# A change to a kernel

A Trainium2 kernel in raw Bass. Each change is traced through the code before it is run; then its result is given, and at the end why.

## The inputs

From the reference program:

~~~python
kernel_name = 'mk_adj_preln_d2_adj_r2_410171'
_drawn_inputs = setup_inputs
def setup_inputs(seed: int=0):
    np.random.seed(seed)
    _w = jnp.asarray
    def _rec_inputs():
        import jax
        import jax.numpy as jnp
        _gk = jax.random.key(seed)
        x = -0.0003929 + 0.9999 * jax.random.normal(jax.random.fold_in(_gk, 1), (8, 1024, 256), jnp.float32)
        _a = jax.random.bernoulli(jax.random.fold_in(_gk, 2), 0.00195312, (8, 1024, 1024))
        _a = jnp.logical_or(_a, jnp.swapaxes(_a, -1, -2))
        _a = jnp.logical_or(_a, jnp.eye(1024, dtype=bool))
        _af = _a.astype(jnp.float32)
        _af = _af * jax.random.uniform(jax.random.fold_in(_gk, 3), (8, 1024, 1024), jnp.float32, 0.05, 1)
        adj = _af
        return (x, adj)
    x, adj = _rec_inputs()
    def _L0_gnn_setup():
        import jax, jax.numpy as jnp
        import numpy as np
        B, N, C_IN, C_OUT = (8, 2048, 256, 256)
        key = jax.random.key(seed)
        k1, k2, k3, k4 = jax.random.split(key, 4)
        node_features = jax.random.normal(k1, (B, N, C_IN), dtype=jnp.float32)
        adj_matrix = jax.random.uniform(k2, (B, N, N), dtype=jnp.float32)
        W = jax.random.normal(k3, (C_IN, C_OUT), dtype=jnp.float32) / np.sqrt(C_IN)
        b = jax.random.normal(k4, (C_OUT,), dtype=jnp.float32) * 0.01
        return {'node_features': node_features, 'adj_matrix': adj_matrix, 'W': W, 'b': b}
    _L0_gnn_all = _L0_gnn_setup()
    _L0_gnn_in = {k: v for k, v in _L0_gnn_all.items() if k in ('W', 'b')}
    del _L0_gnn_all
    def _L1_gnn_setup():
        import jax, jax.numpy as jnp
        import numpy as np
        B, N, D = (8, 1024, 256)
        key = jax.random.key(seed)
        ks = jax.random.split(key, 8)
        scale = 0.5 / np.sqrt(D)
        x = jax.random.normal(ks[0], (B, N, D), dtype=jnp.float32)
        adj = jax.random.uniform(ks[1], (B, N, N), dtype=jnp.float32)
        Wq_w = jax.random.normal(ks[2], (D, D), dtype=jnp.float32) * scale
        Wk_w = jax.random.normal(ks[3], (D, D), dtype=jnp.float32) * scale
        Wv_w = jax.random.normal(ks[4], (D, D), dtype=jnp.float32) * scale
        Wq_b = jnp.zeros((D,), dtype=jnp.float32)
        Wk_b = jnp.zeros((D,), dtype=jnp.float32)
        Wv_b = jnp.zeros((D,), dtype=jnp.float32)
        return {'x': x, 'adj': adj, 'Wq_w': Wq_w, 'Wq_b': Wq_b, 'Wk_w': Wk_w, 'Wk_b': Wk_b, 'Wv_w': Wv_w, 'Wv_b': Wv_b}
    _L1_gnn_all = _L1_gnn_setup()
    _L1_gnn_in = {k: v for k, v in _L1_gnn_all.items() if k in ('Wq_w', 'Wq_b', 'Wk_w', 'Wk_b', 'Wv_w', 'Wv_b')}
    del _L1_gnn_all
    return {'x': x, 'adj': adj, 'L0_gnn_W': _L0_gnn_in['W'], 'L0_gnn_b': _L0_gnn_in['b'], 'L1_gnn_Wq_w': _L1_gnn_in['Wq_w'], 'L1_gnn_Wq_b': _L1_gnn_in['Wq_b'], 'L1_gnn_Wk_w': _L1_gnn_in['Wk_w'], 'L1_gnn_Wk_b': _L1_gnn_in['Wk_b'], 'L1_gnn_Wv_w': _L1_gnn_in['Wv_w'], 'L1_gnn_Wv_b': _L1_gnn_in['Wv_b']}
def setup_inputs(seed=0):
    import zlib
    import numpy as np
    out = dict(_drawn_inputs(seed))
    spreads = {'L1_gnn_Wq_b': (0.0, 0.1), 'L1_gnn_Wk_b': (0.0, 0.8), 'L1_gnn_Wv_b': (0.0, 0.1)}
    factors = {'L0_gnn_b': 6.888}
    for name, (base, spread) in spreads.items():
        noise = np.random.default_rng([zlib.crc32(name.encode()), seed]).standard_normal(out[name].shape)
        drawn = base * np.exp(spread * noise) if base else spread * noise
        out[name] = jnp.asarray(drawn.astype(out[name].dtype))
    for name, factor in factors.items():
        out[name] = (out[name] * factor).astype(out[name].dtype)
    return out
~~~

## The kernel

This version passes the check below. Parts that the changes do not touch are left out, as marked.

~~~python
import concourse.bass as bass
from concourse import mybir
from contextlib import ExitStack
F32 = mybir.dt.float32
F32R = mybir.dt.float32r
ALU = mybir.AluOpType
ACT = mybir.ActivationFunctionType
P = 128
EPS = 1e-5
AHEAD, LEAD = 4, 2
RING = 16 + AHEAD
HALVES = 6
SIDE = {(6, 1): ("y", 1, 0), (6, 3): ("y", 1, 1), (8, 1): ("h", 1, 0), (8, 3): ("h", 1, 1),
        (9, 3): ("v", 1, 0), (10, 3): ("v", 1, 1), (11, 2): ("z", 1, 0), (12, 1): ("z", 1, 1),
        (12, 3): ("v", 1, 2), (13, 2): ("v", 1, 3), (14, 1): ("y", 1, 2), (14, 3): ("y", 1, 3),
        (0, 2): ("h", 0, 2), (1, 1): ("h", 0, 3), (1, 3): ("z", 0, 2), (2, 2): ("z", 0, 3),
        (3, 1): ("v", 0, 4), (4, 1): ("v", 0, 5), (4, 3): ("v", 0, 6), (5, 2): ("v", 0, 7)}
SUMS = {1: [(1, 1)], 3: [(1, 2)], 4: [(1, 3)], 6: [(1, 4), (1, 5)], 8: [(1, 6)], 10: [(1, 7)], 14: [(2, 0)]}
H0 = {9: (2, 0), 10: (2, 1), 11: (2, 2), 12: (2, 3), 14: (2, 4), 0: (1, 5), 2: (1, 6), 3: (1, 7)}
XB = {11: (2, 0), 13: (2, 1), 1: (1, 2), 5: (1, 3)}
X1B = {8: (1, 0), 9: (1, 1), 0: (0, 2), 2: (0, 3)}
STATS = {3: (0, 2), 4: (2, 4), 8: (4, 6), 10: (6, 8)}
def build(nc, x, adj, w0, b0, wq, bq, wk, bk, wv, bv, out):
    B, N, C = x.shape
    CH = C // P
    Q = 512
    NC = N // Q
    KT = N // P
    QT = Q // P
    TILES = NC * KT
    VW = C + 2
    assert (CH, NC, KT, QT, TILES) == (2, 2, 8, 4, 16)
    G, R, W = 4, 32, Q // 4
    adj_v = adj.rearrange("b (c q k r) (h g w) -> b c h g r (q k) w", c=NC, q=G, k=QT, r=R, h=NC, g=G)
    nat_v = adj.rearrange("b (c g k r) m -> b c k g r m", c=NC, g=G, k=QT, r=R)
    x_v = x.rearrange("b (c g k r) d -> b c g r k d", c=NC, g=G, k=QT, r=R)
    out_v = out.rearrange("b (c g k r) d -> b c g r k d", c=NC, g=G, k=QT, r=R)
    LOAD = 16 * G
    with ExitStack() as ctx:
        def sb(name, shape, dt=F32):
            return ctx.enter_context(nc.sbuf_tensor(name, shape, dt))
        def ps(name, shape):
            return ctx.enter_context(nc.psum_tensor(name, shape, F32))
        def sem(name):
            return ctx.enter_context(nc.semaphore(name))
        rows = sb("rows", [P, 2, G * QT, W])
        nat = sb("nat", [P, 2, N])
        a_t = sb("a_t", [P, RING, Q])
        hi = sb("hi", [P, 4, Q], F32R)
        lo = sb("lo", [P, 4, Q], F32R)
# ... lines 51 to 56 left out
        rsum = sb("rsum", [P, KT])
        rinv0 = sb("rinv0", [P, QT])
# ... lines 59 to 77 left out
        nm1 = sb("nm1", [P, 2, 2])
        rstd1 = sb("rstd1", [P, 2, 2])
        nmr1 = sb("nmr1", [P, 2, 2])
        pad = sb("pad", [P, 1])
        ident = sb("ident", [P, P])
        ones = sb("ones", [P, P])
        ones_r = sb("ones_r", [P, P], F32R)
        sums = sb("sums", [P, Q])
        mhalf = sb("mhalf", [P, QT])
        w_hi = sb("w_hi", [P, CH, C], F32R)
        w_lo = sb("w_lo", [P, CH, C], F32R)
        m_hi = sb("m_hi", [P, CH, C], F32R)
        m_lo = sb("m_lo", [P, CH, C], F32R)
        wv_hi = sb("wv_hi", [P, CH, VW], F32R)
# ... lines 92 to 94 left out
        bqk = sb("bqk", [P, 2, CH])
# ... lines 96 to 98 left out
        w_f = xs[:, 16:18, :]
        wq_f = xs[:, 18:20, :]
        wk_f = xs[:, 20:22, :]
        wv_f = xs[:, 22:24, :]
        bank_t = ps("bank_t", [P, Q])
        bank_s = ps("bank_s", [P, Q])
        agg = ps("agg", [P, CH, Q])
        att = ps("att", [P, QT, Q])
        rows_in = [sem(f"rows_in{h}") for h in range(2)]
        nat_in = [sem(f"nat_in{u}") for u in range(2)]
        x_got = [sem(f"x_got{c}") for c in range(NC)]
        weights_in = sem("weights_in")
        biases_in = sem("biases_in")
        stored = sem("stored")
        ident_zero = sem("ident_zero")
        ident_ready = sem("ident_ready")
        ones_ready = sem("ones_ready")
        sums_done = sem("sums_done")
        sums_ready = sem("sums_ready")
        sums_turned = sem("sums_turned")
        bprod_ready = sem("bprod_ready")
        setup_pe = sem("setup_pe")
        setup_dve = sem("setup_dve")
        w_ready = sem("w_ready")
        weights_ready = sem("weights_ready")
        ah_done = sem("ah_done")
# ... lines 125 to 133 left out
        rsum_ready = sem("rsum_ready")
# ... lines 135 to 146 left out
        rinv0_ready = sem("rinv0_ready")
        ht_lo_ready = sem("ht_lo_ready")
        z_lo_ready = sem("z_lo_ready")
# ... lines 150 to 168 left out
        def nth(per, batch, n, by=1):
            return max((batch * per + n + 1) * by, 0)
        def x_tile(a, r):
            return (2 * a + r // QT) % HALVES * QT + r % QT
        def side_at(b, t, pos):
            if (t, pos) not in SIDE:
                return None
            kind, later, n = SIDE[(t, pos)]
            return (kind, b + later, n) if b + later < B else None
        def weight_buf(b, t):
            return t % 4 if b == B - 1 else t % 2
        def adj_buf(n):
            return n % 4 if n < TILES else 2 + n % 2
        def score_bank(b, t):
            return (bank_s[:, :], agg[:, 0], agg[:, 1])[t % 3] if b == B - 1 else bank_s[:, :]
        def side_bank(kind, n, x):
            if n > 0 or x >= (2 if kind in ("h", "z") else QT):
                return bank_t[:, :]
            return {"y": (bank_s[:, :], bank_t[:, :], att[:, 0], att[:, 1]),
                    "h": (bank_s[:, :], bank_t[:, :]),
                    "z": (att[:, 0], att[:, 1]),
                    "v": (att[:, 2], att[:, 3], bank_s[:, :], bank_t[:, :])}[kind][x]
        block = ctx.enter_context(nc.Block())
        @block.sync
        def _(sp):
            def load_rows(chunk):
                a, c, h = chunk // 4, chunk // 2 % 2, chunk % 2
                if chunk > 1:
                    sp.wait_ge(a_t_ready, 4 * (chunk - 1))
                for g in (0, 2, 1, 3):
                    sp.dma_start(rows[R * g:R * g + R, h], adj_v[a, c, h, g]).then_inc(rows_in[h], 16)
            def load_nat(a, k):
                unit = KT * a + k - QT
                if unit > 1:
                    sp.wait_ge(rsum_ready, unit - 1)
                for g in (0, 2, 1, 3):
                    sp.dma_start(nat[R * g:R * g + R, unit % 2],
                                 nat_v[a, k // QT, k % QT, g]).then_inc(nat_in[unit % 2], 16)
            def load_x(a, c):
                s = x_tile(a, QT * c)
                if 2 * a + c >= HALVES:
                    sp.wait_ge(stored, (2 * a + c - HALVES + 1) * LOAD)
                elif a == 2:
                    sp.wait_ge(setup_pe, 1)
                    sp.wait_ge(w_ready, 1)
                for g in (0, 2, 1, 3):
                    sp.dma_start(xs[R * g:R * g + R, s:s + QT], x_v[a, c, g]).then_inc(x_got[c], 16)
            def store(a, c):
                s = x_tile(a, QT * c)
                sp.wait_ge(out_ready, nth(NC, a, c, QT))
                for g in (0, 2, 1, 3):
                    sp.dma_start(out_v[a, c, g], xs[R * g:R * g + R, s:s + QT]).then_inc(stored, 16)
            for g in range(2):
                sp.dma_start(xs[R * g:R * g + R, 0:QT], x_v[0, 0, g]).then_inc(x_got[0], 16)
            for g in range(2):
                sp.dma_start(rows[R * g:R * g + R, 0], adj_v[0, 0, 0, g]).then_inc(rows_in[0], 16)
            for g in range(2):
                sp.dma_start(xs[R * g:R * g + R, QT:2 * QT], x_v[0, 1, g]).then_inc(x_got[1], 16)
            for g in range(2):
                sp.dma_start(rows[R * g:R * g + R, 1], adj_v[0, 0, 1, g]).then_inc(rows_in[1], 16)
            sp.dma_start(b0_all[:, :], b0.rearrange("(a d) -> a d", a=1)
                         .to_broadcast([P, C])).then_inc(biases_in, 16)
            sp.dma_start(bv_all[:, :], bv.rearrange("(a d) -> a d", a=1)
                         .to_broadcast([P, C])).then_inc(biases_in, 16)
            with nc.allow_non_contiguous_dma(reason="two vectors of 256 down the partitions"):
                sp.dma_start(bqk[:, 0], bq.rearrange("(t p) -> p t", p=P)).then_inc(biases_in, 16)
                sp.dma_start(bqk[:, 1], bk.rearrange("(t p) -> p t", p=P)).then_inc(biases_in, 16)
            for dst, src in ((w_f, w0), (wq_f, wq), (wk_f, wk), (wv_f, wv)):
                sp.dma_start(dst, src.rearrange("(t p) d -> p t d", p=P)).then_inc(weights_in, 16)
            load_rows(2)
            load_rows(3)
            load_nat(0, 4)
            load_nat(0, 5)
            load_x(1, 0)
            load_rows(4)
            load_x(1, 1)
            load_nat(0, 6)
            load_nat(0, 7)
            load_rows(5)
            load_nat(1, 0)
            load_nat(1, 1)
            load_rows(6)
            load_nat(1, 2)
# ... lines 252 to 268 left out
            for part in range(2):
                sp.wait_ge(out_ready, nth(NC, B - 1, 0, QT) + 2 * part + 2)
                for g in range(2):
                    sp.dma_start(out_v[B - 1, 1, g][:, 2 * part:2 * part + 2],
                                 xs[R * g:R * g + R, s + 2 * part:s + 2 * part + 2]).then_inc(stored, 16)
            sp.wait_ge(stored, nth(NC, B - 1, 0, LOAD) + 2 * LOAD)
        @block.gpsimd
        def _(pool):
            def rstd_x(a, c):
                pool.wait_ge(st0_ready, nth(NC, a, c))
                pool.wait_ge(h0_hi_ready, nth(KT, a - 1, QT * c + QT - 1))
                pool.tensor_tensor(rstd0[:, c], ve0[:, c], mhalf[:, 0:QT], ALU.pow).then_inc(pow0, 1)
                pool.wait_ge(pow0, nth(NC, a, c))
                pool.tensor_tensor(nmr0[:, c], nm0[:, c], rstd0[:, c], ALU.mult).then_inc(ln0_ready, 1)
            def rstd_x1(a, n):
                pool.wait_ge(st1_ready, nth(4, a, n))
                pool.tensor_tensor(rstd1[:, n % 2], ve1[:, n % 2], mhalf[:, 0:2],
                                   ALU.pow).then_inc(pow1, 1)
                pool.wait_ge(pow1, nth(4, a, n))
                pool.tensor_tensor(nmr1[:, n % 2], nm1[:, n % 2], rstd1[:, n % 2],
                                   ALU.mult).then_inc(ln1_ready, 1)
            def adj_lo(n):
                pool.wait_ge(a_hi_ready, n + 1)
                pool.tensor_tensor(lo[:, adj_buf(n)], a_t[:, n % RING], hi[:, adj_buf(n)],
                                   ALU.subtract).then_inc(a_lo_ready, 1)
            def add_b0(a, pair):
                s = x_tile(a, 2 * pair)
                pool.wait_ge(biases_in, 4 * 16)
                pool.wait_ge(h0_ready, nth(KT, a, 2 * pair + 1))
                pool.tensor_tensor(xs[:, s:s + 2], xs[:, s:s + 2],
                                   b0_all[:, None, :].to_broadcast([P, 2, C]),
                                   ALU.add).then_inc(xb_ready, 1)
            def add_bv(a, pair):
                s = x_tile(a, 2 * pair)
                pool.wait_ge(h1_ready, nth(KT, a, 2 * pair + 1))
                pool.tensor_tensor(xs[:, s:s + 2], xs[:, s:s + 2],
                                   bv_all[:, None, :].to_broadcast([P, 2, C]),
                                   ALU.add).then_inc(x1b_ready, 1)
            pool.memset(ident[:, :], 0.0).then_inc(ident_zero, 1)
            pool.memset(mhalf[:, :], -0.5)
            pool.wait_ge(ident_zero, 1)
            pool.affine_select(out=ident[:, :], in_=ident[:, :], compare_op=ALU.not_equal,
                               fill=1.0, base=0, pattern=[[-1, P]],
                               channel_multiplier=1).then_inc(ident_ready, 1)
            pool.wait_ge(ident_ready, 1)
            rstd_x(0, 0)
            adj_lo(0)
# ... lines 316 to 344 left out
            for b in range(B):
                for t in range(TILES):
                    if t in (7, 15) and b + 1 < B:
                        rstd_x1(b + 1, 1 if t == 7 else 3)
                    w = weight_buf(b, t)
                    pool.wait_ge(p_hi_ready, nth(TILES, b, t))
                    pool.tensor_tensor(lo[:, w], pf[:, t % 2], hi[:, w],
                                       ALU.subtract).then_inc(p_lo_ready, 1)
# ... lines 353 to 364 left out
        def _(act):
            def h0_relu(a, r):
                c, s = r // QT, x_tile(a, r)
                act.wait_ge(ln0_ready, nth(NC, a, c))
                act.wait_ge(h0_ready, nth(KT, a, r - 2))
                act.activation(hf[:, r % 2], xs[:, s], ACT.Relu,
                               bias=nmr0[:, c, r % QT:r % QT + 1],
                               scale=rstd0[:, c, r % QT:r % QT + 1]).then_inc(hf_ready, 1)
                act.wait_ge(ah_done, nth(TILES, a - 1, KT + r))
                act.activation(h0_hi[:, r], xs[:, s], ACT.Relu,
                               bias=nmr0[:, c, r % QT:r % QT + 1],
                               scale=rstd0[:, c, r % QT:r % QT + 1]).then_inc(h0_hi_ready, 1)
            def row_sums(a, k):
                unit = KT * a + k - QT
                act.wait_ge(nat_in[unit % 2], (unit // 2 + 1) * LOAD)
                act.wait_ge(rinv0_ready, nth(NC, a - 1, k // QT))
                act.activation(nat[:, unit % 2], nat[:, unit % 2], ACT.Copy,
                               accum_out=rsum[:, k:k + 1]).then_inc(rsum_ready, 1)
            def adj_hi(n):
                act.wait_ge(a_t_ready, n + 1)
                act.wait_ge(ah_done, max(n - 3, 0) if n < TILES else n - 1)
                act.activation(hi[:, adj_buf(n)], a_t[:, n % RING], ACT.Copy).then_inc(a_hi_ready, 1)
            def g_split(a, c):
                act.wait_ge(ah_done, nth(TILES, a, KT * c + KT - 1))
                for k in range(CH):
                    act.activation(g_hi[:, k], agg[:, k], ACT.Copy).then_inc(g_hi_ready, 1)
            def h1_relu(a, n):
                act.wait_ge(ln1_ready, nth(4, a, n))
                if n % 2 == 0:
                    act.wait_ge(ht_done, nth(4, a, n - 1))
                for k in range(2):
                    act.activation(h1[:, 2 * (n % 2) + k], xs[:, x_tile(a, 2 * n + k)], ACT.Relu,
                                   bias=nmr1[:, n % 2, k:k + 1],
                                   scale=rstd1[:, n % 2, k:k + 1]).then_inc(h1_ready, 1)
            def side_hi(side):
                if side is None or side[0] == "y":
                    return
                kind, a, n = side
                bank = side_bank(*side)
                cols = slice(Q * (n // 2), Q * (n // 2) + Q)
                if kind == "h":
                    act.wait_ge(ht_done, nth(4, a, n))
                    act.activation(ht_hi[:, n % 2, cols], bank, ACT.Copy).then_inc(ht_hi_ready, 1)
                elif kind == "z":
                    act.wait_ge(z_done, nth(4, a, n))
                    act.activation(z_hi[:, n % 2, cols], bank, ACT.Identity,
                                   bias=bz[:, n % 2:n % 2 + 1]).then_inc(z_hi_ready, 1)
                else:
                    act.wait_ge(v_done, nth(KT, a, n))
                    act.activation(v_hi[:, n, 0:C], bank[:, 0:C], ACT.Copy).then_inc(v_hi_ready, 1)
            for g in range(2, G):
                act.dma_start(xs[R * g:R * g + R, 0:QT], x_v[0, 0, g]).then_inc(x_got[0], 16)
            for g in range(2, G):
                act.dma_start(rows[R * g:R * g + R, 0], adj_v[0, 0, 0, g]).then_inc(rows_in[0], 16)
            for g in range(2, G):
                act.dma_start(xs[R * g:R * g + R, QT:2 * QT], x_v[0, 1, g]).then_inc(x_got[1], 16)
            for g in range(2, G):
                act.dma_start(rows[R * g:R * g + R, 1], adj_v[0, 0, 1, g]).then_inc(rows_in[1], 16)
            for n in range(KT):
                h0_relu(0, n)
                adj_hi(n)
            adj_hi(8)
            adj_hi(9)
            g_split(0, 0)
            act.wait_ge(sums_done, 1)
            act.activation(sums[:, :], bank_s[:, :], ACT.Copy).then_inc(sums_ready, 1)
            adj_hi(10)
            adj_hi(11)
            row_sums(0, 4)
            row_sums(0, 5)
            h1_relu(0, 0)
            adj_hi(12)
            adj_hi(13)
            h1_relu(0, 1)
            adj_hi(14)
            side_hi(("h", 0, 0))
            side_hi(("h", 0, 1))
            adj_hi(15)
            row_sums(0, 6)
            row_sums(0, 7)
            h0_relu(1, 0)
            side_hi(("z", 0, 0))
            side_hi(("z", 0, 1))
            h0_relu(1, 1)
            adj_hi(16)
            g_split(0, 1)
            for r in range(QT):
                side_hi(("v", 0, r))
            adj_hi(17)
            h0_relu(1, 2)
            h0_relu(1, 3)
            h1_relu(0, 2)
            h1_relu(0, 3)
# ... lines 458 to 461 left out
            for b in range(B):
                for t in range(TILES):
# ... lines 464 to 475 left out
                    act.wait_ge(p_ready, nth(TILES, b, t))
                    act.activation(hi[:, w], pf[:, t % 2], ACT.Copy).then_inc(p_hi_ready, 1)
                    n = TILES * (b + 1) + t + AHEAD
                    if n < TILES * B:
# ... lines 480 to 495 left out
        def _(dve):
            def h0_split(a, r):
                dve.wait_ge(hf_ready, nth(KT, a, r))
                dve.wait_ge(h0_hi_ready, nth(KT, a, r))
                dve.tensor_tensor(h0_lo[:, r], hf[:, r % 2], h0_hi[:, r],
                                  ALU.subtract).then_inc(h0_ready, 1)
            def stats_x(a, r0, r1):
                dve.wait_ge(x_got[r0 // QT], nth(1, a, 0, LOAD))
                for r in range(r0, r1):
                    dve.bn_stats(st0[:, r % QT], xs[:, x_tile(a, r)]).then_inc(bn0, 1)
                if r1 % QT:
                    return
                c = r0 // QT
                dve.wait_ge(bn0, nth(KT, a, r1 - 1))
                dve.memset(pad[:, :], 0.0)
                for r in range(QT):
                    dve.bn_aggr(mv0[:, c, r], st0[:, r]).then_inc(mv0_ready, 1)
                dve.wait_ge(ln0_ready, nth(NC, a - 1, c))
                dve.wait_ge(mv0_ready, nth(KT, a, QT * c + QT - 1))
                dve.tensor_scalar(ve0[:, c], mv0[:, c, :, 1], EPS, None, ALU.add)
                dve.tensor_scalar(nm0[:, c], mv0[:, c, :, 0], -1.0, None, ALU.mult).then_inc(st0_ready, 1)
            def transpose_tile(n):
                if n % QT == 0:
                    dve.wait_ge(rows_in[n // QT % 2], (n // QT // 2 + 1) * LOAD)
                cols = slice(R * (n % QT), R * (n % QT) + R)
                dve.transpose(a_t[:, n % RING].rearrange("p (k q r) -> p k q r", k=QT, q=G),
                              rows[:, n // QT % 2, :, cols].rearrange("p (q k) r -> p k q r", q=G),
                              ).then_inc(a_t_ready, 1)
            def g_rest(a, c):
                for k in range(CH):
                    dve.wait_ge(g_hi_ready, nth(4, a, 2 * c + k))
                    dve.tensor_tensor(g_lo[:, k], agg[:, k], g_hi[:, k],
                                      ALU.subtract).then_inc(g_lo_ready, 1)
            def invert_sums(a, c):
                if a > 0 or c > 0:
                    dve.wait_ge(rsum_ready, nth(KT, a, QT * c + QT - 1 - QT))
                    dve.reciprocal(rinv0[:, :], rsum[:, QT * c:QT * c + QT]).then_inc(rinv0_ready, 1)
                else:
                    dve.wait_ge(sums_turned, 1)
                    dve.reciprocal(rinv0[:, :], bank_t[:, 0:QT]).then_inc(rinv0_ready, 1)
            def layer0_end(a, n):
                bank = side_bank("y", a, n)
                dve.wait_ge(y_done, nth(4, a, n))
                dve.wait_ge(rinv0_ready, nth(NC, a, n // 2))
                dve.wait_ge(xb_ready, nth(4, a, n))
                for k in range(2):
                    r = 2 * n + k
                    s = x_tile(a, r)
                    ins = dve.scalar_tensor_tensor(xs[:, s], bank[:, C * k:C * k + C],
                                                   rinv0[:, r % QT:r % QT + 1], xs[:, s],
                                                   ALU.mult, ALU.add)
                ins.then_inc(x1_ready, 1)
                dve.wait_ge(x1_ready, nth(4, a, n))
                for k in range(2):
                    dve.bn_stats(st1[:, k], xs[:, x_tile(a, 2 * n + k)]).then_inc(bn1, 1)
                dve.wait_ge(bn1, nth(KT, a, 2 * n + 1))
                dve.memset(pad[:, :], 0.0)
                for k in range(2):
                    dve.bn_aggr(mv1[:, n % 2, k], st1[:, k]).then_inc(mv1_ready, 1)
                dve.wait_ge(mv1_ready, nth(KT, a, 2 * n + 1))
                dve.tensor_scalar(ve1[:, n % 2], mv1[:, n % 2, :, 1], EPS, None, ALU.add)
                dve.tensor_scalar(nm1[:, n % 2], mv1[:, n % 2, :, 0], -1.0, None,
                                  ALU.mult).then_inc(st1_ready, 1)
            def side_lo(side):
# ... lines 560 to 570 left out
                elif kind == "z":
                    dve.wait_ge(z_hi_ready, nth(4, a, n))
                    dve.scalar_tensor_tensor(z_lo[:, n % 2, cols], bank, bz[:, n % 2:n % 2 + 1],
                                             z_hi[:, n % 2, cols], ALU.add,
                                             ALU.subtract).then_inc(z_lo_ready, 1)
                else:
                    dve.wait_ge(v_hi_ready, nth(KT, a, n))
# ... lines 578 to 581 left out
            def output(a, c):
                dve.wait_ge(pv_done, nth(TILES, a, KT * c + KT - 1))
                dve.wait_ge(x1b_ready, nth(4, a, 2 * c + 1))
                dve.reciprocal(rinv1[:, :], att[:, :, C]).then_inc(rinv1_ready, 1)
                dve.wait_ge(rinv1_ready, nth(NC, a, c))
                for r in range(QT):
                    s = x_tile(a, QT * c + r)
                    dve.scalar_tensor_tensor(xs[:, s], att[:, r, 0:C], rinv1[:, r:r + 1],
                                             xs[:, s], ALU.mult, ALU.add).then_inc(out_ready, 1)
            def output_last():
                a, c = B - 1, NC - 1
                dve.wait_ge(x1b_ready, nth(4, a, 3))
                for r in range(QT):
                    s = x_tile(a, QT * c + r)
                    dve.wait_ge(last_row, r + 1)
                    dve.reciprocal(rinv1[:, r:r + 1], att[:, r, C:C + 1]).then_inc(rinv1_ready, 1)
                    dve.wait_ge(rinv1_ready, nth(NC, a, c - 1) + r + 1)
                    dve.scalar_tensor_tensor(xs[:, s], att[:, r, 0:C], rinv1[:, r:r + 1],
                                             xs[:, s], ALU.mult, ALU.add).then_inc(out_ready, 1)
            links = [0]
            def link(ins):
                links[0] += 1
                ins.then_inc(setup_dve, 1)
                dve.wait_ge(setup_dve, links[0])
            def split_w():
                dve.wait_ge(biases_in, 4 * 16)
                dve.wait_ge(weights_in, 4 * 16)
                dve.tensor_tensor(bprod[:, :], bqk[:, 0], bqk[:, 1], ALU.mult).then_inc(bprod_ready, 1)
                link(dve.tensor_copy(w_hi[:, :, :], w_f))
                dve.tensor_tensor(w_lo[:, :, :], w_f, w_hi[:, :, :], ALU.subtract).then_inc(w_ready, 1)
            def split_products(k):
                dve.wait_ge(setup_pe, 1)
                dve.tensor_copy(m_hi[:, k], att[:, k, 0:C])
                link(dve.tensor_copy(wv_hi[:, k, 0:C + 1], att[:, CH + k, 0:C + 1]))
                dve.tensor_tensor(m_lo[:, k], att[:, k, 0:C], m_hi[:, k], ALU.subtract)
                dve.tensor_tensor(wv_lo[:, k, 0:C + 1], att[:, CH + k, 0:C + 1],
                                  wv_hi[:, k, 0:C + 1], ALU.subtract)
                if k:
                    link(dve.tensor_copy(bz[:, :], att[:, 0, C:C + CH]))
                    dve.tensor_copy(s0[:, :], att[:, 0, C + CH:C + CH + 1]).then_inc(weights_ready, 1)
                    dve.wait_ge(weights_ready, 1)
            dve.memset(ones[:, :], 1.0)
            dve.memset(ones_r[:, :].bitcast(F32), 1.0).then_inc(ones_ready, 1)
            dve.memset(v_hi[:, :, C:VW].bitcast(F32), 1.0)
            dve.memset(wv_hi[:, :, C + 1:VW].bitcast(F32), 0.0)
            dve.memset(wv_lo[:, :, C + 1:VW].bitcast(F32), 0.0)
            stats_x(0, 0, 4)
            transpose_tile(0)
            transpose_tile(1)
            h0_split(0, 0)
            transpose_tile(2)
            stats_x(0, 4, 8)
            h0_split(0, 1)
            for r in range(2, 7):
                transpose_tile(r + 1)
                h0_split(0, r)
            h0_split(0, 7)
            split_w()
            transpose_tile(8)
            transpose_tile(9)
            g_rest(0, 0)
            transpose_tile(10)
            transpose_tile(11)
            split_products(0)
            invert_sums(0, 0)
            layer0_end(0, 0)
            transpose_tile(12)
            layer0_end(0, 1)
            split_products(1)
            transpose_tile(13)
            stats_x(1, 0, 4)
            transpose_tile(14)
            side_lo(("h", 0, 0))
            side_lo(("h", 0, 1))
            transpose_tile(15)
# ... lines 657 to 701 left out
        def _(pe):
            def three(dst, l_hi, l_lo, r_hi, r_lo, start, stop):
                n = r_lo.shape[-1]
                pe.matmul(dst, l_hi, r_hi, start=start, stop=False)
                pe.matmul(dst[:, 0:n], l_hi, r_lo, start=False, stop=False)
                return pe.matmul(dst, l_lo, r_hi, start=False, stop=stop)
            def weight_products():
                pe.wait_ge(bprod_ready, 1)
                pe.wait_ge(biases_in, 4 * 16)
                pe.wait_ge(weights_in, 4 * 16)
                for k in range(CH):
                    ch = slice(P * k, P * k + P)
                    for o in range(CH):
                        pe.matmul(att[:, k, 0:C], wk_f[:, o, ch], wq_f[:, o, :],
                                  start=(o == 0), stop=(o == CH - 1))
                    for o in range(CH):
                        pe.transpose(att[:, CH + k, P * o:P * o + P], wv_f[:, o, ch], ident[:, :])
                    for o in range(CH):
                        pe.matmul(att[:, CH + k, C:C + 1], wk_f[:, o, ch], bqk[:, 0, o:o + 1],
                                  start=(o == 0), stop=(o == CH - 1))
                for k in range(CH):
                    for o in range(CH):
                        pe.matmul(att[:, 0, C + k:C + k + 1], wq_f[:, o, P * k:P * k + P],
                                  bqk[:, 1, o:o + 1], start=(o == 0), stop=(o == CH - 1))
                for o in range(CH):
                    mm = pe.matmul(att[:, 0, C + CH:C + CH + 1], ones[:, :], bprod[:, o:o + 1],
                                   start=(o == 0), stop=(o == CH - 1))
                mm.then_inc(setup_pe, 1)
            def sum_rows(n):
                pe.matmul(bank_s[:, :], ones_r[:, :], hi[:, adj_buf(n)], start=(n == 0), stop=False)
                return pe.matmul(bank_s[:, :], ones_r[:, :], lo[:, adj_buf(n)], start=False,
                                 stop=(n == KT - 1))
            def turn_sums():
                pe.wait_ge(sums_ready, 1)
                for k in range(QT):
                    mm = pe.matmul(bank_t[:, k:k + 1], sums[0:1, P * k:P * k + P], ones[0:1, 0:1],
                                   start=True, stop=True)
                mm.then_inc(sums_turned, 1)
            def scores(b, t):
                c, kt = t // KT, t % KT
                if b == B - 1 and t in (1, 2):
                    pe.wait_ge(g_lo_ready, nth(4, b, 3))
                elif b == B - 1 and t > 2:
                    pe.wait_ge(p_ready, nth(TILES, b, t - 3))
                else:
                    pe.wait_ge(p_ready, nth(TILES, b, t - 1))
                if b == 0 and t == 0:
                    pe.wait_ge(v_lo_ready, nth(KT, b, 2))
                if kt % QT == 0 and c == 0:
                    pe.wait_ge(z_lo_ready, nth(4, b, 2 * (kt // QT) + 1))
                rows_t = slice(P * kt, P * kt + P)
                for k in range(CH):
                    mm = three(score_bank(b, t), z_hi[:, k, rows_t], z_lo[:, k, rows_t],
                               ht_hi[:, k, Q * c:Q * c + Q], ht_lo[:, k, Q * c:Q * c + Q],
                               k == 0, k == CH - 1)
                mm.then_inc(s_done, 1)
            def aggregate(n):
                a, tile = n // TILES, n % TILES
                m = tile % KT
                if m == 0:
                    pe.wait_ge(g_lo_ready, nth(4, a, 2 * (tile // KT) - 1))
                if tile < KT:
                    pe.wait_ge(h0_ready, nth(KT, a, m))
                pe.wait_ge(a_lo_ready, n + 1)
                if n < KT:
                    mm = sum_rows(n)
                    if n == KT - 1:
                        mm.then_inc(sums_done, 1)
                for k in range(CH):
                    ch = slice(P * k, P * k + P)
                    mm = three(agg[:, k], h0_hi[:, m, ch], h0_lo[:, m, ch],
                               hi[:, adj_buf(n)], lo[:, adj_buf(n)], m == 0, m == KT - 1)
                mm.then_inc(ah_done, 1)
            def values(b, t):
                kt, w = t % KT, weight_buf(b, t)
# ... lines 777 to 781 left out
                for r in range(QT):
# ... lines 783 to 786 left out
                               v_hi[:, kt], v_lo[:, kt], kt == 0, kt == KT - 1)
                    if b == B - 1 and t == TILES - 1:
                        mm.then_inc(last_row, 1)
                if b < B - 1 or t < TILES - 1:
                    mm.then_inc(pv_done, 1)
            def bank_free(kind, a, n):
                if a == 0 and kind == "y" and n == 0:
                    pe.wait_ge(sums_ready, 1)
                elif a == 0 and kind == "y" and n == 1:
                    pe.wait_ge(rinv0_ready, 1)
                elif a == 0 and kind == "y":
                    pe.wait_ge(z_lo_ready, n - 1)
                elif a == 0 and kind == "h" and n < 2:
                    pe.wait_ge(x1_ready, n + 1)
                elif a == 0 and kind == "h" and n == 2:
                    pe.wait_ge(v_lo_ready, 4)
                elif a == 0 and kind == "z" and n < 2 or a == 0 and kind == "v" and n < 2:
                    pe.wait_ge(weights_ready, 1)
                elif a == 0 and kind == "v" and n in (2, 3):
                    pe.wait_ge(ht_lo_ready, n - 1)
                elif kind == "y" and n % 2 == 0:
                    pe.wait_ge(v_lo_ready, nth(KT, a, 2 * n - 1))
                elif kind == "y":
                    pe.wait_ge(x1_ready, nth(4, a, n - 1))
                elif kind == "h" and n % 2 == 0:
                    pe.wait_ge(x1_ready, nth(4, a, n + 1))
                elif kind == "h":
                    pe.wait_ge(ht_lo_ready, nth(4, a, n - 1))
                elif kind == "z" and n == 0:
                    pe.wait_ge(v_lo_ready, nth(KT, a, 1))
                elif kind == "z" and n == 2:
                    pe.wait_ge(ht_lo_ready, nth(4, a, 3))
                elif kind == "z":
                    pe.wait_ge(z_lo_ready, nth(4, a, n - 1))
                elif n == 0:
                    pe.wait_ge(ht_lo_ready, nth(4, a, 1))
                elif n in (2, 4):
                    pe.wait_ge(z_lo_ready, nth(4, a, n - 1))
                else:
                    pe.wait_ge(v_lo_ready, nth(KT, a, n - 1))
            def side(op):
                if op is None:
                    return
                kind, a, n = op
                bank = side_bank(*op)
                if kind == "y":
                    pe.wait_ge(w_ready, 1)
                    pe.wait_ge(g_lo_ready, nth(4, a, 2 * (n // 2) + 1))
                    bank_free(*op)
                    for r in range(2):
                        q = slice(P * (2 * (n % 2) + r), P * (2 * (n % 2) + r) + P)
                        for k in range(CH):
                            mm = three(bank[:, C * r:C * r + C], g_hi[:, k, q], g_lo[:, k, q],
                                       w_hi[:, k], w_lo[:, k], k == 0, k == CH - 1)
                    mm.then_inc(y_done, 1)
                elif kind == "h":
                    pe.wait_ge(h1_ready, nth(KT, a, QT * (n // 2) + QT - 1))
                    bank_free(*op)
                    for r in range(QT):
                        mm = pe.transpose(bank[:, P * r:P * r + P],
                                          h1[:, r, P * (n % 2):P * (n % 2) + P], ident[:, :])
                    mm.then_inc(ht_done, 1)
                elif kind == "z":
                    dd = slice(P * (n % 2), P * (n % 2) + P)
                    cols = slice(Q * (n // 2), Q * (n // 2) + Q)
                    bank_free(*op)
                    for k in range(CH):
                        pe.wait_ge(ht_lo_ready, nth(4, a, 2 * (n // 2) + k))
                        mm = three(bank, m_hi[:, k, dd], m_lo[:, k, dd],
                                   ht_hi[:, k, cols], ht_lo[:, k, cols], k == 0, k == CH - 1)
                    mm.then_inc(z_done, 1)
                else:
                    pe.wait_ge(ht_lo_ready, nth(4, a, 2 * (n // QT) + 1))
                    bank_free(*op)
                    rows_n = slice(P * n, P * n + P)
                    for k in range(CH):
                        mm = three(bank[:, 0:VW], ht_hi[:, k, rows_n], ht_lo[:, k, rows_n],
                                   wv_hi[:, k], wv_lo[:, k], k == 0, k == CH - 1)
                    mm.then_inc(v_done, 1)
            pe.wait_ge(ident_ready, 1)
            pe.wait_ge(ones_ready, 1)
            for n in range(8):
                aggregate(n)
            weight_products()
            turn_sums()
            side(("y", 0, 0))
            side(("y", 0, 1))
            for n in range(8, 12):
                aggregate(n)
            side(("h", 0, 0))
            side(("h", 0, 1))
# ... lines 878 to 911 left out
_INS = ["x", "adj", "L0_gnn_W", "L0_gnn_b", "L1_gnn_Wq_w", "L1_gnn_Wq_b", "L1_gnn_Wk_w",
        "L1_gnn_Wk_b", "L1_gnn_Wv_w", "L1_gnn_Wv_b"]
def kernel(**inputs):
# ... lines 915 to 919 left out
    for name in _INS:
        a = _np.ascontiguousarray(inputs[name])
        arrays[f"in_{name}_dram"] = a
        args.append(nc.dram_tensor(f"in_{name}_dram", a.shape, mybir.dt.from_np(a.dtype),
                                   kind="ExternalInput").ap())
    out = nc.dram_tensor("out_dram", inputs["x"].shape, F32, kind="ExternalOutput").ap()
# ... lines 926 to 929 left out
~~~

## The check

Each version is built for the chip and then run in the instruction-level simulator with its race detector on. The run must end, and the outputs must be finite and agree with the reference within bounds. A version can fail by a data race, a semaphore race, a deadlock, NaN or inf, wrong values, a read of memory that it has not written, or a refusal by the build. The simulator fills memory that was never written with NaN and refuses most reads of bytes that still belong to an earlier tile.

## Change 1, to the kernel above

~~~diff
--- before.py
+++ after.py
@@ -81,8 +81,6 @@
         pad = sb("pad", [P, 1])
         ident = sb("ident", [P, P])
         ones = sb("ones", [P, P])
-        ones_r = sb("ones_r", [P, P], F32R)
-        sums = sb("sums", [P, Q])
         mhalf = sb("mhalf", [P, QT])
         w_hi = sb("w_hi", [P, CH, C], F32R)
         w_lo = sb("w_lo", [P, CH, C], F32R)
@@ -109,13 +107,11 @@
         x_got = [sem(f"x_got{c}") for c in range(NC)]
         weights_in = sem("weights_in")
         biases_in = sem("biases_in")
+        broadcasts_in = sem("broadcasts_in")
         stored = sem("stored")
         ident_zero = sem("ident_zero")
         ident_ready = sem("ident_ready")
-        ones_ready = sem("ones_ready")
-        sums_done = sem("sums_done")
-        sums_ready = sem("sums_ready")
-        sums_turned = sem("sums_turned")
+        nat_first = sem("nat_first")
         bprod_ready = sem("bprod_ready")
         setup_pe = sem("setup_pe")
         setup_dve = sem("setup_dve")
@@ -198,9 +194,15 @@
                 for g in (0, 2, 1, 3):
                     sp.dma_start(rows[R * g:R * g + R, h], adj_v[a, c, h, g]).then_inc(rows_in[h], 16)
             def load_nat(a, k):
-                unit = KT * a + k - QT
+                if a == 0 and k < 2:
+                    for g in (0, 2, 1, 3):
+                        sp.dma_start(a_t[R * g:R * g + R, 16 + 2 * k:18 + 2 * k],
+                                     nat_v[a, 0, k, g].rearrange("r (j m) -> r j m", j=2)
+                                     ).then_inc(nat_first, 16)
+                    return
+                unit = KT * a + k - 2
                 if unit > 1:
-                    sp.wait_ge(rsum_ready, unit - 1)
+                    sp.wait_ge(rsum_ready, unit + 1)
                 for g in (0, 2, 1, 3):
                     sp.dma_start(nat[R * g:R * g + R, unit % 2],
                                  nat_v[a, k // QT, k % QT, g]).then_inc(nat_in[unit % 2], 16)
@@ -220,6 +222,11 @@
                     sp.dma_start(out_v[a, c, g], xs[R * g:R * g + R, s:s + QT]).then_inc(stored, 16)
             for g in range(2):
                 sp.dma_start(xs[R * g:R * g + R, 0:QT], x_v[0, 0, g]).then_inc(x_got[0], 16)
+            for dst, src in ((wk_f, wk), (wq_f, wq)):
+                sp.dma_start(dst, src.rearrange("(t p) d -> p t d", p=P)).then_inc(weights_in, 16)
+            with nc.allow_non_contiguous_dma(reason="two vectors of 256 down the partitions"):
+                sp.dma_start(bqk[:, 0], bq.rearrange("(t p) -> p t", p=P)).then_inc(biases_in, 16)
+                sp.dma_start(bqk[:, 1], bk.rearrange("(t p) -> p t", p=P)).then_inc(biases_in, 16)
             for g in range(2):
                 sp.dma_start(rows[R * g:R * g + R, 0], adj_v[0, 0, 0, g]).then_inc(rows_in[0], 16)
             for g in range(2):
@@ -227,21 +234,20 @@
             for g in range(2):
                 sp.dma_start(rows[R * g:R * g + R, 1], adj_v[0, 0, 1, g]).then_inc(rows_in[1], 16)
             sp.dma_start(b0_all[:, :], b0.rearrange("(a d) -> a d", a=1)
-                         .to_broadcast([P, C])).then_inc(biases_in, 16)
+                         .to_broadcast([P, C])).then_inc(broadcasts_in, 16)
             sp.dma_start(bv_all[:, :], bv.rearrange("(a d) -> a d", a=1)
-                         .to_broadcast([P, C])).then_inc(biases_in, 16)
-            with nc.allow_non_contiguous_dma(reason="two vectors of 256 down the partitions"):
-                sp.dma_start(bqk[:, 0], bq.rearrange("(t p) -> p t", p=P)).then_inc(biases_in, 16)
-                sp.dma_start(bqk[:, 1], bk.rearrange("(t p) -> p t", p=P)).then_inc(biases_in, 16)
-            for dst, src in ((w_f, w0), (wq_f, wq), (wk_f, wk), (wv_f, wv)):
-                sp.dma_start(dst, src.rearrange("(t p) d -> p t d", p=P)).then_inc(weights_in, 16)
+                         .to_broadcast([P, C])).then_inc(broadcasts_in, 16)
             load_rows(2)
+            load_nat(0, 0)
+            load_nat(0, 1)
             load_rows(3)
-            load_nat(0, 4)
-            load_nat(0, 5)
+            load_nat(0, 2)
+            load_nat(0, 3)
             load_x(1, 0)
             load_rows(4)
             load_x(1, 1)
+            load_nat(0, 4)
+            load_nat(0, 5)
             load_nat(0, 6)
             load_nat(0, 7)
             load_rows(5)
@@ -293,7 +299,7 @@
                                    ALU.subtract).then_inc(a_lo_ready, 1)
             def add_b0(a, pair):
                 s = x_tile(a, 2 * pair)
-                pool.wait_ge(biases_in, 4 * 16)
+                pool.wait_ge(broadcasts_in, 2 * 16)
                 pool.wait_ge(h0_ready, nth(KT, a, 2 * pair + 1))
                 pool.tensor_tensor(xs[:, s:s + 2], xs[:, s:s + 2],
                                    b0_all[:, None, :].to_broadcast([P, 2, C]),
@@ -375,7 +381,13 @@
                                bias=nmr0[:, c, r % QT:r % QT + 1],
                                scale=rstd0[:, c, r % QT:r % QT + 1]).then_inc(h0_hi_ready, 1)
             def row_sums(a, k):
-                unit = KT * a + k - QT
+                if a == 0 and k < 2:
+                    act.wait_ge(nat_first, (k + 1) * LOAD)
+                    first = a_t[:, 16 + 2 * k:18 + 2 * k].rearrange("p j m -> p (j m)")
+                    act.activation(first, first, ACT.Copy,
+                                   accum_out=rsum[:, k:k + 1]).then_inc(rsum_ready, 1)
+                    return
+                unit = KT * a + k - 2
                 act.wait_ge(nat_in[unit % 2], (unit // 2 + 1) * LOAD)
                 act.wait_ge(rinv0_ready, nth(NC, a - 1, k // QT))
                 act.activation(nat[:, unit % 2], nat[:, unit % 2], ACT.Copy,
@@ -414,40 +426,50 @@
                     act.activation(v_hi[:, n, 0:C], bank[:, 0:C], ACT.Copy).then_inc(v_hi_ready, 1)
             for g in range(2, G):
                 act.dma_start(xs[R * g:R * g + R, 0:QT], x_v[0, 0, g]).then_inc(x_got[0], 16)
+            for dst, src in ((wv_f, wv), (w_f, w0)):
+                act.dma_start(dst, src.rearrange("(t p) d -> p t d", p=P)).then_inc(weights_in, 16)
             for g in range(2, G):
                 act.dma_start(rows[R * g:R * g + R, 0], adj_v[0, 0, 0, g]).then_inc(rows_in[0], 16)
             for g in range(2, G):
                 act.dma_start(xs[R * g:R * g + R, QT:2 * QT], x_v[0, 1, g]).then_inc(x_got[1], 16)
             for g in range(2, G):
                 act.dma_start(rows[R * g:R * g + R, 1], adj_v[0, 0, 1, g]).then_inc(rows_in[1], 16)
-            for n in range(KT):
+            for n in range(3):
+                h0_relu(0, n)
+            adj_hi(0)
+            h0_relu(0, 3)
+            for n in range(1, 4):
+                adj_hi(n)
+            for n in range(4, KT):
                 h0_relu(0, n)
                 adj_hi(n)
             adj_hi(8)
             adj_hi(9)
+            row_sums(0, 0)
+            row_sums(0, 1)
             g_split(0, 0)
-            act.wait_ge(sums_done, 1)
-            act.activation(sums[:, :], bank_s[:, :], ACT.Copy).then_inc(sums_ready, 1)
+            row_sums(0, 2)
+            row_sums(0, 3)
             adj_hi(10)
             adj_hi(11)
-            row_sums(0, 4)
-            row_sums(0, 5)
             h1_relu(0, 0)
             adj_hi(12)
             adj_hi(13)
             h1_relu(0, 1)
+            row_sums(0, 4)
             adj_hi(14)
             side_hi(("h", 0, 0))
             side_hi(("h", 0, 1))
             adj_hi(15)
-            row_sums(0, 6)
-            row_sums(0, 7)
+            row_sums(0, 5)
             h0_relu(1, 0)
             side_hi(("z", 0, 0))
             side_hi(("z", 0, 1))
+            row_sums(0, 6)
             h0_relu(1, 1)
             adj_hi(16)
             g_split(0, 1)
+            row_sums(0, 7)
             for r in range(QT):
                 side_hi(("v", 0, r))
             adj_hi(17)
@@ -527,12 +549,8 @@
                     dve.tensor_tensor(g_lo[:, k], agg[:, k], g_hi[:, k],
                                       ALU.subtract).then_inc(g_lo_ready, 1)
             def invert_sums(a, c):
-                if a > 0 or c > 0:
-                    dve.wait_ge(rsum_ready, nth(KT, a, QT * c + QT - 1 - QT))
-                    dve.reciprocal(rinv0[:, :], rsum[:, QT * c:QT * c + QT]).then_inc(rinv0_ready, 1)
-                else:
-                    dve.wait_ge(sums_turned, 1)
-                    dve.reciprocal(rinv0[:, :], bank_t[:, 0:QT]).then_inc(rinv0_ready, 1)
+                dve.wait_ge(rsum_ready, nth(KT, a, QT * c + QT - 1))
+                dve.reciprocal(rinv0[:, :], rsum[:, QT * c:QT * c + QT]).then_inc(rinv0_ready, 1)
             def layer0_end(a, n):
                 bank = side_bank("y", a, n)
                 dve.wait_ge(y_done, nth(4, a, n))
@@ -604,7 +622,7 @@
                 ins.then_inc(setup_dve, 1)
                 dve.wait_ge(setup_dve, links[0])
             def split_w():
-                dve.wait_ge(biases_in, 4 * 16)
+                dve.wait_ge(biases_in, 2 * 16)
                 dve.wait_ge(weights_in, 4 * 16)
                 dve.tensor_tensor(bprod[:, :], bqk[:, 0], bqk[:, 1], ALU.mult).then_inc(bprod_ready, 1)
                 link(dve.tensor_copy(w_hi[:, :, :], w_f))
@@ -621,33 +639,34 @@
                     dve.tensor_copy(s0[:, :], att[:, 0, C + CH:C + CH + 1]).then_inc(weights_ready, 1)
                     dve.wait_ge(weights_ready, 1)
             dve.memset(ones[:, :], 1.0)
-            dve.memset(ones_r[:, :].bitcast(F32), 1.0).then_inc(ones_ready, 1)
             dve.memset(v_hi[:, :, C:VW].bitcast(F32), 1.0)
             dve.memset(wv_hi[:, :, C + 1:VW].bitcast(F32), 0.0)
             dve.memset(wv_lo[:, :, C + 1:VW].bitcast(F32), 0.0)
             stats_x(0, 0, 4)
+            split_w()
+            h0_split(0, 0)
+            h0_split(0, 1)
+            h0_split(0, 2)
             transpose_tile(0)
             transpose_tile(1)
-            h0_split(0, 0)
             transpose_tile(2)
+            h0_split(0, 3)
             stats_x(0, 4, 8)
-            h0_split(0, 1)
-            for r in range(2, 7):
-                transpose_tile(r + 1)
+            transpose_tile(3)
+            split_products(0)
+            for r in range(4, 8):
+                transpose_tile(r)
                 h0_split(0, r)
-            h0_split(0, 7)
-            split_w()
             transpose_tile(8)
             transpose_tile(9)
             g_rest(0, 0)
             transpose_tile(10)
             transpose_tile(11)
-            split_products(0)
+            split_products(1)
             invert_sums(0, 0)
             layer0_end(0, 0)
             transpose_tile(12)
             layer0_end(0, 1)
-            split_products(1)
             transpose_tile(13)
             stats_x(1, 0, 4)
             transpose_tile(14)
@@ -707,7 +726,7 @@
                 return pe.matmul(dst, l_lo, r_hi, start=False, stop=stop)
             def weight_products():
                 pe.wait_ge(bprod_ready, 1)
-                pe.wait_ge(biases_in, 4 * 16)
+                pe.wait_ge(biases_in, 2 * 16)
                 pe.wait_ge(weights_in, 4 * 16)
                 for k in range(CH):
                     ch = slice(P * k, P * k + P)
@@ -727,16 +746,6 @@
                     mm = pe.matmul(att[:, 0, C + CH:C + CH + 1], ones[:, :], bprod[:, o:o + 1],
                                    start=(o == 0), stop=(o == CH - 1))
                 mm.then_inc(setup_pe, 1)
-            def sum_rows(n):
-                pe.matmul(bank_s[:, :], ones_r[:, :], hi[:, adj_buf(n)], start=(n == 0), stop=False)
-                return pe.matmul(bank_s[:, :], ones_r[:, :], lo[:, adj_buf(n)], start=False,
-                                 stop=(n == KT - 1))
-            def turn_sums():
-                pe.wait_ge(sums_ready, 1)
-                for k in range(QT):
-                    mm = pe.matmul(bank_t[:, k:k + 1], sums[0:1, P * k:P * k + P], ones[0:1, 0:1],
-                                   start=True, stop=True)
-                mm.then_inc(sums_turned, 1)
             def scores(b, t):
                 c, kt = t // KT, t % KT
                 if b == B - 1 and t in (1, 2):
@@ -763,10 +772,6 @@
                 if tile < KT:
                     pe.wait_ge(h0_ready, nth(KT, a, m))
                 pe.wait_ge(a_lo_ready, n + 1)
-                if n < KT:
-                    mm = sum_rows(n)
-                    if n == KT - 1:
-                        mm.then_inc(sums_done, 1)
                 for k in range(CH):
                     ch = slice(P * k, P * k + P)
                     mm = three(agg[:, k], h0_hi[:, m, ch], h0_lo[:, m, ch],
@@ -790,12 +795,8 @@
                 if b < B - 1 or t < TILES - 1:
                     mm.then_inc(pv_done, 1)
             def bank_free(kind, a, n):
-                if a == 0 and kind == "y" and n == 0:
-                    pe.wait_ge(sums_ready, 1)
-                elif a == 0 and kind == "y" and n == 1:
-                    pe.wait_ge(rinv0_ready, 1)
-                elif a == 0 and kind == "y":
-                    pe.wait_ge(z_lo_ready, n - 1)
+                if a == 0 and kind == "y":
+                    pe.wait_ge(z_lo_ready, max(n - 1, 0))
                 elif a == 0 and kind == "h" and n < 2:
                     pe.wait_ge(x1_ready, n + 1)
                 elif a == 0 and kind == "h" and n == 2:
@@ -864,11 +865,9 @@
                                    wv_hi[:, k], wv_lo[:, k], k == 0, k == CH - 1)
                     mm.then_inc(v_done, 1)
             pe.wait_ge(ident_ready, 1)
-            pe.wait_ge(ones_ready, 1)
+            weight_products()
             for n in range(8):
                 aggregate(n)
-            weight_products()
-            turn_sums()
             side(("y", 0, 0))
             side(("y", 0, 1))
             for n in range(8, 12):
~~~

### Trace

1. Hunks in order.
- SBUF: `ones_r` and `sums` go. Semaphores `ones_ready`, `sums_done`, `sums_ready`, `sums_turned` go; `broadcasts_in` and `nat_first` come.
- `load_nat`: batch 0 units k=0,1 go into `a_t` slots 16..19 and signal `nat_first`. The rest use unit = 8a+k-2 and, for unit > 1, wait `rsum_ready >= unit+1`.
- SP and ACT preludes: weights and `bqk` load earlier; `b0_all`/`bv_all` signal `broadcasts_in`.
- Pool: `add_b0` waits `broadcasts_in >= 32`.
- ACT: `row_sums` gets a first-units branch, and the start-up order changes to cover k=0..7.
- DVE: `invert_sums` always reads `rsum`; `split_w` and `split_products` move earlier.
- PE: `sum_rows` and `turn_sums` go; `weight_products` runs first; `bank_free` changes for y.

2. Space. 512 + 2048 bytes per partition are freed and no buffer is added, so SBUF shrinks. No PSUM tensor is added.

3. Shapes of the new DMA. The destination `a_t[R*g:R*g+R, 16+2k:18+2k]` is [32, 2, 512]. The source row of 1024 is split with j=2 into [32, 2, 512]. k=0 covers slots 16,17 and k=1 covers 18,19; RING is 20, so both are in bounds. ACT reads `"p j m -> p (j m)"`, which is 1024 contiguous SBUF elements. That is a legal operand.

4. Can the ring overwrite the row data early? `transpose_tile(16)` is the first to write slot 16. On DVE, `invert_sums(0,0)` waits `rsum_ready >= 4` before `transpose_tile(12)`. Counts 1 and 2 are the reads of slots 16..19, so that wait closes the reuse.

5. `nat_first` counts. `load_nat(0, 0)` issues four DMAs of +16, 64 in all. The next SP line, `load_nat(0, 1)`, issues four more on the same semaphore, up to 128. The branch returns without any wait. `load_rows(2)`'s wait `a_t_ready >= 4` stands before both of them, not between. The reader for k=0 is `act.wait_ge(nat_first, (k + 1) * LOAD)`, that is 64.
Question: does 64 mean that unit 0 has landed? All eight DMAs can be in flight together. The Trainium skill's DMA page states that completion is not FIFO per issuing engine, and that two in-flight DMAs sharing one semaphore can satisfy the first's threshold with the second's increments. An example is 48 from unit 0 plus 16 from unit 1: the wait passes while one 32-partition group of slots 16,17 is still being written. ACT then reads and rewrites those bytes in place.
Could another wait cover it? Before `row_sums(0,0)` ACT waits only for `a_t_ready`, `ah_done`, `ln0_ready` and `h0_ready`. The latest is `adj_hi(9)`, which needs `a_t_ready >= 10` from chunk 2. None of them depends on the `nat_first` DMAs. The wait of 128 for k=1 is exact, since it needs all eight. The k=0 wait stays open.

6. Contrast with the other transfers. nat units: unit 0 (k=2) signals `nat_in[0]`; unit 2 (k=4) waits `rsum_ready >= 3`, the completion of k=2's sum, so only one load is in flight per semaphore. Unit 3 waits 4. For a=1, k=0, unit 6 waits 7, which is k=5's sum, the user of unit 3+1=4... correction: k=5 is unit 3 and k=6 is unit 4. Count 7 is the sum of k=6, unit 4, buffer 0, which matches unit 6. The formula holds.
`x_got[0]`: `load_x(1,0)` follows `a_t_ready >= 8`, and DVE passes `stats_x(0,0,4)` before any transpose. `x_got[1]` gets its second load after `a_t_ready >= 12`, past `stats_x(0,4,8)`.

7. Weights and biases. Four DMAs (two SP, two ACT) give `weights_in` 64, and every wait asks for all 64. `biases_in` is 32 of 32 and `broadcasts_in` 32 of 32. Waits for full totals cannot be met by a subset.

8. Removed `ones_ready`. PE reads `ones` in `weight_products`, after `bprod_ready >= 1`. DVE's memset of `ones` stands ahead of `bprod`'s multiply on a strict FIFO engine, with semaphore waits between. `ones_r` has no readers left. `ident` is still covered by `ident_ready`.

9. PSUM. `weight_products` writes `att[:,0..3]` first. `split_products(0)` waits `setup_pe`; `split_products(1)` reads later. z and v waits on `weights_ready` keep PE out until then. y(0,0) and y(0,1) use `bank_s` and `bank_t`, which no longer have earlier users. y(0,2) waits `z_lo_ready >= 1` and y(0,3) waits 2, freeing att 0 and 1.

10. Start-up deadlock? ACT `h0_relu(0,2)` waits `h0_ready >= 1`; DVE supplies it before transpose 0. `adj_hi(0)` then needs transpose 0, after `h0_split(0,2)`, whose relu has already been issued. `h0_relu(0,3)` needs `h0_ready` 2. `adj_hi(3)` needs transpose 3, after `stats_x(0,4,8)`, which waits only for `x_got[1]` and earlier bn results. `adj_hi(4)` needs `ah_done` 1, from PE after `weight_products`, whose inputs come from DMA, `split_w`, DVE's memset of `ones` and GpSimd's `ident`. No cycle appears in the printed lines.

11. Row-sum progress. SP `load_nat(0,7)` waits `rsum_ready >= 6`, `row_sums(0,5)`, which ACT runs after `adj_hi(15)`; that needs chunk 3, loaded before. `load_rows(4)` for tiles 16..19 is also ahead of it. `row_sums(0,7)` now stands after `g_split(0,1)`. DVE's `invert_sums(0,1)` is in the omitted lines, so its order against `g_rest(0,1)` cannot be checked.

12. Finding. The k=0 wait on `nat_first` can be met by increments of k=1's DMAs. The overlap exists structurally on every run, since both groups are issued back to back with no intervening wait; a data race on slots 16,17 follows from the same hole. Values may be right in a given timing, so the detector's ambiguity at the semaphore is the first failure expected. Everything else printed closes. The forecast is a semaphore race.

Verdict before the run: it fails with a semaphore race (chance of passing: 10 in 100).

### Result

The version failed with a semaphore race.

~~~text
SemaphoreRace: Activation (I-1656) waits for semaphore $112 nat_first >= 64, which can be met by SP (I-71) (incremented it to 16), SP (I-72) (incremented it to 32), SP (I-73) (incremented it to 48), SP (I-74) (incremented it to 64) and also by SP (I-75) (incremented it to 80), SP (I-76) (incremented it to 96), SP (I-77) (incremented it to 112), SP (I-78) (incremented it to 128): on hardware the wait may pass after either.
~~~

## Trying a fix

Step 5 found this fault: Activation I-1656 is the `k=0` wait for 64, SP I-71 to I-74 are unit 0's DMAs, and SP I-75 to I-78 are unit 1's. A repair must give each unit its own semaphore; making SP wait between the units would only serialise independent loads.

~~~diff
--- before.py
+++ after.py
@@ -112,5 +112,5 @@
         ident_zero = sem("ident_zero")
         ident_ready = sem("ident_ready")
-        nat_first = sem("nat_first")
+        nat_first = [sem(f"nat_first{k}") for k in range(2)]
         bprod_ready = sem("bprod_ready")
         setup_pe = sem("setup_pe")
@@ -199,5 +199,5 @@
                         sp.dma_start(a_t[R * g:R * g + R, 16 + 2 * k:18 + 2 * k],
                                      nat_v[a, 0, k, g].rearrange("r (j m) -> r j m", j=2)
-                                     ).then_inc(nat_first, 16)
+                                     ).then_inc(nat_first[k], 16)
                     return
                 unit = KT * a + k - 2
@@ -383,5 +383,5 @@
             def row_sums(a, k):
                 if a == 0 and k < 2:
-                    act.wait_ge(nat_first, (k + 1) * LOAD)
+                    act.wait_ge(nat_first[k], LOAD)
                     first = a_t[:, 16 + 2 * k:18 + 2 * k].rearrange("p j m -> p (j m)")
                     act.activation(first, first, ACT.Copy,
~~~

Each `nat_first[k]` receives exactly four increments of 16, so 64 needs all four DMAs of that unit and no other increment exists. The patch adds one semaphore and no wait, so it brings no new cycle; the change had removed more semaphores than it added. The remaining risk is a fault the first message hid, most likely in the left-out placement of `invert_sums(0, 1)` or the later loads. The printed counts close, so a pass is expected. Chance of passing: 87 in 100.

The patched version passed the check.

The run confirms the patch under the check: the message is gone and no hidden fault showed. The patched version was not run on a chip. The patch cures the fault, since 64 on `nat_first[k]` takes all four DMAs of that unit. It adds no order between the two units' loads, which may still overlap. The try's "must" is too strong: a wait for all 128 before the first sum, or an SP wait for unit 0's 64 before unit 1's DMAs are issued, would close the race too. The SP wait would therefore not "only serialise" the loads. The printed lines show no other place to mend. The forecast's worry about `invert_sums(0, 1)` rested on left-out lines.

## Why change 1 failed

The deciding rule is in the DMA page of the Trainium skill: completion is not FIFO per issuing engine, so a later DMA on the same semaphore can fill an earlier one's count. Before the change, neighbouring units alternated between the two `nat_in` semaphores, and `rsum_ready` held back the next load on each.

A chip could meet the fault: if the wait passed early, ACT could sum a unit still arriving in slots 16 and 17, giving a wrong `rsum[:, 0:1]` and so a wrong `rinv0`. It would also write those bytes in place beside the DMA. The wrong value itself was not run.

The trace in hindsight. The forecast was right, and step 5 decided it. Step 6 first calls count 7 "k=5's sum"; the seventh sum is k=6, unit 4, as it corrects there. Step 12's "The overlap exists structurally on every run" is too strong: the missing order is certain, the overlap only possible. Its data race on slots 16 and 17 is closed in the patched version, where `nat_first[0]` covers unit 0. The pass also settles, for the simulator, what step 11 could not check, the place of `invert_sums(0, 1)` in the left-out lines.

To carry over. When a change issues several groups of DMAs on one semaphore, check that a wait which proves the earlier group complete stands between the groups' issues or that each group has its own semaphore; otherwise a wait for the full total of everything in flight is exact.
